# A change to a kernel

A Trainium2 kernel in Tile. Each change is traced through the code before it is run; then its result is given, and at the end why.

## The inputs

From the reference program:

~~~python
kernel_name = 'mk_adaln_d2_jaxref_r8_c41b63'
~~~

The reference program's inputs, by name, type and shape:

~~~text
L0_attn_x: float32 [8, 512, 128]
L0_attn_Wq: float32 [128, 128]
L0_attn_bq: float32 [128]
L0_attn_Aq: float32 [8, 128]
L0_attn_Bq: float32 [128, 8]
L0_attn_Wk: float32 [128, 128]
L0_attn_bk: float32 [128]
L0_attn_Ak: float32 [8, 128]
L0_attn_Bk: float32 [128, 8]
L0_attn_Wv: float32 [128, 128]
L0_attn_bv: float32 [128]
L0_attn_Av: float32 [8, 128]
L0_attn_Bv: float32 [128, 8]
L0_attn_Wo: float32 [128, 128]
L0_attn_bo: float32 [128]
L0_attn_Ao: float32 [8, 128]
L0_attn_Bo: float32 [128, 8]
L0_ffn_w_router: float32 [8, 128]
L0_ffn_W1: float32 [8, 512, 128]
L0_ffn_b1: float32 [8, 512]
L0_ffn_W2: float32 [8, 128, 512]
L0_ffn_b2: float32 [8, 128]
L0_ffn_Ws1: float32 [512, 128]
L0_ffn_bs1: float32 [512]
L0_ffn_Ws2: float32 [128, 512]
L0_ffn_bs2: float32 [128]
L0_c: float32 [8, 128]
L0_wmod: float32 [128, 768]
L1_attn_conv_w: float32 [128, 1, 4]
L1_attn_conv_b: float32 [128]
L1_attn_Win: float32 [128, 80]
L1_attn_b_in: float32 [80]
L1_attn_Wout: float32 [16, 128]
L1_attn_b_out: float32 [128]
L1_attn_A_log: float32 [16]
L1_ffn_dw_kernel: float32 [128, 1, 3]
L1_ffn_dw_bias: float32 [128]
L1_ffn_pw_w: float32 [128, 128]
L1_ffn_pw_b: float32 [128]
L1_ffn_router_w: float32 [8, 128]
L1_ffn_router_b: float32 [8]
L1_ffn_expert_w: float32 [8, 128, 128]
L1_ffn_expert_b: float32 [8, 128]
L1_ffn_out_w: float32 [128, 128]
L1_ffn_out_b: float32 [128]
L1_ffn_norm_w: float32 [128]
L1_ffn_ff_down_w: float32 [32, 128]
L1_ffn_ff_down_b: float32 [32]
L1_ffn_ff_up_w: float32 [128, 32]
L1_ffn_ff_up_b: float32 [128]
L1_c: float32 [8, 128]
L1_wmod: float32 [128, 768]
~~~

## The kernel

This version passes the check below. Parts that the changes do not touch are left out, as marked.

~~~python
import math
from contextlib import ExitStack
import concourse.bass as bass
import concourse.tile as tile
from concourse import mybir
from concourse.masks import make_identity
from concourse._compat import with_exitstack
from concourse.bass import IndirectOffsetOnAxis
FP = mybir.dt.float32
I32 = mybir.dt.int32
U32 = mybir.dt.uint32
AF = mybir.ActivationFunctionType
ALU = mybir.AluOpType
AX = mybir.AxisListType
PSUM = bass.MemoryType.PSUM
B, S, D = 8, 512, 128
P = 128
NC4 = S // P
NT = B * NC4
NE, NF = 8, 4
# ... lines 21 to 25 left out
BLK = 256
PB = (6, 2)
PC = tuple(n * NC4 for n in PB)
CAP = tuple(n * S for n in PB)
NBLK = tuple(2 * n * S // BLK + NE - 1 for n in PB)
def home(b):
    return (0, b) if b < PB[0] else (1, b - PB[0])
# ... lines 33 to 44 left out
        self.engine, self.pin = engine, pin
# ... lines 46 to 69 left out
):
    nc = tc.nc
    V, A, G, T, Q = nc.vector, nc.scalar, nc.gpsimd, nc.tensor, nc.sync
    const = ctx.enter_context(tc.tile_pool(name="const", bufs=1))
    stat = ctx.enter_context(tc.tile_pool(name="stat", bufs=4))
# ... lines 75 to 77 left out
        return const.tile(shape, FP, tag=name, name=name)
# ... lines 79 to 81 left out
    for b in range(B):
        xb = ct([P, NC4, D], f"x{b}")
        nc.sync.dma_start(out=xb, in_=x_in[b].rearrange("(c p) d -> p c d", p=P))
        xs.append(xb)
    ident = ct([P, P], "ident")
# ... lines 87 to 117 left out
    def col(name, i=0, n=1):
        a = COLS[name][0] + i
        return pc[:, a : a + n]
# ... lines 121 to 124 left out
    tri = ct([P, NE, NE], "tri")
# ... lines 126 to 128 left out
    ones = ct([P, P], "ones")
    V.memset(ones, 1.0)
    before = ct([P, P], "before")
# ... lines 132 to 158 left out
    ga_rows = ct([P, B, D], "ga_rows")
# ... lines 160 to 162 left out
    with tc.tile_pool(name="ps0", bufs=3, space=PSUM) as ps0:
# ... lines 164 to 217 left out
    def modulate(dst, pt, mod, ks, kc, b):
        A.activation(
# ... lines 220 to 222 left out
            bias=mod[:, ks, b : b + 1],
            scale=mod[:, kc, b : b + 1],
# ... lines 225 to 240 left out
    def ranks(p, pool, on):
        shape = [P, NC4, NE, NE]
        pj = p.unsqueeze(2).to_broadcast(shape)
        pe = p.unsqueeze(3).to_broadcast(shape)
        gt = pool.tile(shape, FP, tag="rk_gt", name="rk_gt", bufs=1)
        eq = pool.tile(shape, FP, tag="rk_eq", name="rk_eq", bufs=1)
        V.tensor_tensor(gt, pj, pe, ALU.is_gt)
        V.tensor_tensor(eq, pj, pe, ALU.is_equal)
        G.tensor_tensor(eq, eq, tri.unsqueeze(1).to_broadcast(shape), ALU.mult)
        on.tensor_tensor(gt, gt, eq, ALU.add)
        rk = pool.tile([P, NC4, NE], FP, tag="rk", name="rk")
        if on is V:
            V.tensor_reduce(rk, gt, AX.X, ALU.add)
        else:
            folded(rk, gt)
        return rk
    def bc8(t):
        return t.unsqueeze(2).to_broadcast([P, NC4, NE])
    def root_begin(r, var, eps, scale=None, on=None):
# ... lines 260 to 273 left out
    dram = ctx.enter_context(tc.tile_pool(name="rows", bufs=1, space=bass.MemoryType.DRAM))
    x_rows = [dram.tile([NE * CAP[h], D], FP, tag=f"x_rows{h}", name=f"x_rows{h}") for h in range(2)]
    y_rows = [dram.tile([NBLK[h] * BLK, D], FP, tag=f"y_rows{h}", name=f"y_rows{h}") for h in range(2)]
    g_rows = [dram.tile([NE, S], FP, tag=f"g_rows{b}", name=f"g_rows{b}") for b in range(B)]
# ... lines 278 to 287 left out
    pin = tc.keep_in_program_order
    V, A, G, Q = (InOrder(e, pin) for e in (V, A, G, Q))
# ... lines 290 to 292 left out
    with tc.tile_pool(name="at", bufs=2) as at, tc.tile_pool(name="sc", bufs=4, space=PSUM) as psc, tc.tile_pool(
        name="mx", bufs=2, space=PSUM
    ) as pmx:
# ... lines 296 to 303 left out
        def pair(name):
            return pmx.tile([P, 2, S], FP, tag="mx", name=name)
        def bank(name):
            return psc.tile([P, NC4, P], FP, tag="sc", name=name)
        def flat(ps):
            return ps.rearrange("p c t -> p (c t)")
# ... lines 310 to 340 left out
        def values(b):
            ht = batch[b]["ht"]
            ps = bank("pv")
# ... lines 344 to 385 left out
        def scores(t, half):
# ... lines 387 to 389 left out
            for i in range(2):
                j = 2 * half + i
                r = 32 * j
                ps = flat(bank("ps"))
                pin(
                    T.matmul(
                        ps, lhsT=kt[r : r + 32, kc * P : (kc + 1) * P], rhs=qt[r : r + 32, :], start=True, stop=True
# ... lines 397 to 405 left out
        def weigh(g, qc):
            b, m = g // 4, g % 4
            q = slice(P * qc, P * qc + P)
            ps = bank("av")
# ... lines 410 to 436 left out
        def channels_back(b):
# ... lines 438 to 443 left out
            wo = at.tile([P, D], FP, tag="wo", name="wo")
# ... lines 445 to 456 left out
        after = {}
# ... lines 458 to 496 left out
        def tokens(b, step):
# ... lines 498 to 504 left out
            elif step <= NC4:
# ... lines 506 to 508 left out
                A.activation(
# ... lines 510 to 512 left out
                    bias=chosen["nm"][:, c : c + 1],
                    scale=rs2[:, b * NC4 + c : b * NC4 + c + 1],
# ... lines 515 to 528 left out
        def route(b):
            h, j = home(b)
            hh, i4 = half[h], slice(NC4 * j, NC4 * j + NC4)
# ... lines 532 to 539 left out
        def choose(b, step):
            h, j = home(b)
            hh, i4 = half[h], slice(NC4 * j, NC4 * j + NC4)
# ... lines 543 to 549 left out
            elif step == 2:
                sm = stat.tile([P, NC4], FP, tag="sm4", name="sm4")
                V.tensor_reduce(sm, pr, AX.X, ALU.add)
                V.reciprocal(sm, sm)
                G.tensor_tensor(pr, pr, bc8(sm), ALU.mult)
            elif step == 3:
                chosen["rk"] = ranks(pr, fr, G)
            else:
                rk = chosen.pop("rk")
                sel = chosen[b] = fr.tile([P, NC4, NE], FP, tag="sel", name="sel")
                V.tensor_scalar(sel, rk, 2.0, None, ALU.is_lt)
                which = hh["which"][:, :, i4, :]
                for k in range(2):
                    V.tensor_scalar(which[:, k, :, :], rk, float(k), None, ALU.is_equal)
                G.tensor_tensor(hh["gate"][:, i4, 0:NE], sel, pr, ALU.mult)
                tmp = fr.tile([P, 2, NC4, NE], FP, tag="tmp", name="tmp")
                G.tensor_tensor(tmp, which, pr.unsqueeze(1).to_broadcast([P, 2, NC4, NE]), ALU.mult)
                folded(hh["gates"][:, :, i4], tmp)
        def place(b, step):
            h, j = home(b)
            hh, i4 = half[h], slice(NC4 * j, NC4 * j + NC4)
            if step == 0:
                sel = chosen[b]
                ps = bank("pcount")
                counts = [ps[:, k, 0 : NC4 * NE] for k in range(2)]
                for m, dst in zip((before, ones), counts):
                    pin(T.matmul(dst, lhsT=m, rhs=sel.rearrange("p c e -> p (c e)"), start=True, stop=True))
                cnt = fr.tile([P, 2, NC4 * NE], FP, tag="cnt", name="cnt")
                A.copy(cnt, ps[:, 0:2, 0 : NC4 * NE])
                chosen["cnt"] = cnt
            elif step == 1:
                cnt = chosen.pop("cnt")
                ahead, tot = (cnt[:, k, :].rearrange("p (c e) -> p e c", e=NE) for k in range(2))
                nxt = hh["next"]
# ... lines 584 to 587 left out
            else:
                inc = chosen.pop("inc")
                tmp = fr.tile([P, 2, NC4, NE], FP, tag="tmp", name="tmp")
                at_e = inc.rearrange("p e c -> p c e").unsqueeze(1).to_broadcast([P, 2, NC4, NE])
                G.tensor_tensor(tmp, hh["which"][:, :, i4, :], at_e, ALU.mult)
                folded(hh["xrows"][:, :, i4], tmp)
                ux = chosen["ux", b] = fr.tile([P, 2, NC4], U32, tag="ux", name="ux")
                G.tensor_copy(ux, hh["xrows"][:, :, i4])
        def scatter(b, n):
            h, _ = home(b)
# ... lines 598 to 608 left out
        def table(h, step):
            hh, n, j = half[h], NBLK[h], CAP[h] // BLK
            shape = [P, n, NE]
            def tt(m, name):
                return fr.tile([P, NBLK[0] * NE], FP, tag=name, name=name, bufs=1)[:, 0:m]
            if step == 0:
                own = stat.tile([P, NE], FP, tag="own", name="own")
                V.scalar_tensor_tensor(own, count[:, 0:NE], -float(CAP[h]), hh["next"], ALU.mult, ALU.add)
                cmp = tt(NE * j, "cmp").rearrange("p (e j) -> p e j", j=j)
                steps = stat.tile([P, CAP[0] // BLK], FP, tag="steps", name="steps")[:, 0:j]
                V.tensor_scalar(steps, count[:, 0:j], float(BLK), None, ALU.mult)
                V.tensor_tensor(
                    cmp,
                    own.unsqueeze(2).to_broadcast([P, NE, j]),
                    steps.unsqueeze(1).to_broadcast([P, NE, j]),
                    ALU.is_gt,
                )
                ends = stat.tile([P, NE], FP, tag="ends", name="ends")
                V.tensor_reduce(ends, cmp, AX.X, ALU.add)
                cmp = tt(NE * NE, "cmp").rearrange("p (e j) -> p e j", j=NE)
                V.tensor_tensor(cmp, ends.unsqueeze(1).to_broadcast([P, NE, NE]), tri, ALU.mult)
                ahead = stat.tile([P, NE], FP, tag="ahead", name="ahead")
                V.tensor_reduce(ahead, cmp, AX.X, ALU.add)
                V.tensor_tensor(ends, ends, ahead, ALU.add)
                V.tensor_scalar(ahead, ahead, float(BLK), None, ALU.mult)
                V.scalar_tensor_tensor(hh["shift"], count[:, 0:NE], -float(CAP[h]), ahead, ALU.mult, ALU.add)
                blocks["ends"] = ends
            elif step == 1:
                cmb = blocks["cmb"] = tt(n * NE, "cmb").rearrange("p (n e) -> p n e", e=NE)
                V.tensor_tensor(
                    cmb,
                    count[:, 0:n].unsqueeze(2).to_broadcast(shape),
                    blocks.pop("ends").unsqueeze(1).to_broadcast(shape),
# ... lines 642 to 644 left out
                V.tensor_reduce(of, cmb, AX.X, ALU.add)
                V.tensor_scalar(of, of, float(NE - 1), None, ALU.min)
                V.tensor_copy(hh["of"], of)
                V.tensor_tensor(
                    cmb, of.unsqueeze(2).to_broadcast(shape), count[:, 0:NE].unsqueeze(1).to_broadcast(shape), ALU.is_equal
                )
            elif step == 2:
                wide = tt(n * NE, "wide").rearrange("p (n e) -> p n e", e=NE)
                V.tensor_tensor(wide, blocks["cmb"], hh["shift"].unsqueeze(1).to_broadcast(shape), ALU.mult)
                row0 = tt(n, "of")
                V.tensor_reduce(row0, wide, AX.X, ALU.add)
                V.scalar_tensor_tensor(row0, count[:, 0:n], float(BLK), row0, ALU.mult, ALU.subtract)
                V.tensor_scalar(row0, row0, float(NE * CAP[h] - BLK), None, ALU.min)
                V.tensor_copy(hh["row0"], row0)
            else:
                f = step - 3
                wide = tt(n * NE, "wide").rearrange("p (n e) -> p n e", e=NE)
                b1 = col("b1", 0, NE * NF).rearrange("p (e f) -> p f e", f=NF)
                G.tensor_tensor(wide, blocks["cmb"], b1[:, f : f + 1, :].to_broadcast(shape), ALU.mult)
                folded(hh["bias"][:, :, f], wide)
        def rows_back(h):
            hh = half[h]
            shape = [P, 2, PC[h], NE]
            tmp = fr.tile([P, 2 * PC[0] * NE], FP, tag="tmph", name="tmph", bufs=1)[:, 0 : 2 * PC[h] * NE]
            tmp = tmp.rearrange("p (k c e) -> p k c e", k=2, e=NE)
            V.tensor_tensor(
                tmp, hh["which"], hh["shift"].unsqueeze(1).unsqueeze(1).to_broadcast(shape), ALU.mult
            )
            yr = stat.tile([P, 2, PC[0]], FP, tag="yr", name="yr", bufs=1)[:, :, 0 : PC[h]]
            V.tensor_reduce(yr, tmp, AX.X, ALU.add)
            V.tensor_tensor(hh["yrows"], yr, hh["xrows"], ALU.add)
        def fill(h, i, n):
            wide = x_rows[h].rearrange("(p r) d -> p (r d)", p=P).rearrange("p (k s) -> p k s", s=P)
            Q.dma_start(out=wide[:, i : i + n, :], in_=zeros.unsqueeze(1).to_broadcast([P, n, P]))
        fills = [(h, i) for h in range(2) for i in range(0, NE * CAP[h] * D // P // P, 16)]
        for k, (h, i) in enumerate(fills):
            at_slot(2 * k, lambda h=h, i=i: fill(h, i, 16))
        steps = [(tokens, i) for i in range(NC4 + 2)] + [(turn,), (route,)]
        steps += [(choose, i) for i in range(5)] + [(place, i) for i in range(3)] + [(scatter, i) for i in range(2 * NC4)]
        when_slot = (51, 54, 55, 56, 57, 58, 62, 64, 66, 68, 70, 72, 76, 78, 80, 82)
        when_slot += tuple(84 + 2 * i for i in range(2 * NC4))
        for b in range(B - 1):
            for (do, *args), s in zip(steps, when_slot):
                at_slot(32 * b + s, lambda do=do, b=b, args=args: do(b, *args))
        for i in range(TABLE):
            at_slot(32 * PB[0] + 52 + (4 * i if i < 3 else 2 * i + 6), lambda i=i: table(0, i))
        def slot(s):
# ... lines 692 to 698 left out
            for do in after.get(s, []):
                do()
# ... lines 701 to 703 left out
        def when(t, do, *args):
            events.setdefault(t, []).append(lambda: do(*args))
        def lt(shape, name, tag=None, bufs=1):
            return lw.tile(shape, FP, tag=tag or name, name=name, bufs=bufs)
        def b4(b):
            return slice(NC4 * b, NC4 * b + NC4)
        shared, turned = {}, {}
        def routed(h, i):
            def fetch(it):
                e, r = (
                    nc.values_load(
# ... lines 715 to 718 left out
                        skip_runtime_bounds_check_because="held to the last one by a minimum",
                    )
                    for name, most in (("of", NE - 1), ("row0", NE * CAP[h] - BLK))
# ... lines 722 to 724 left out
                Q.dma_start(out=it["xg"], in_=x_rows[h][bass.ds(r, BLK), :].rearrange("(c p) d -> p c d", p=P))
                it["w1"] = fr.tile([P, NF * P], FP, tag="w1b", name="w1b", bufs=3)
                Q.dma_start(out=it["w1"], in_=w1t[:, bass.ds(e, 1), :].rearrange("p o f -> p (o f)"))
            def fetch_2(it):
                it["w2"] = fr.tile([P, NF, D], FP, tag="w2b", name="w2b", bufs=3)
                Q.dma_start(
# ... lines 731 to 733 left out
            def turn_in(it):
                ps = bank("pxt")
                for c in range(2):
                    pin(T.transpose(ps[:, c, :], it["xg"][:, c, :], ident))
                it["x"] = fw.tile([P, BLK], FP, tag="xt", name="xt")
                V.tensor_copy(it["x"], flat(ps)[:, 0:BLK])
            def leave(it, py):
                yb = fw.tile([P, 2, D], FP, tag="yb", name="yb", bufs=3)
                A.copy(yb, py[:, 0:2, :])
                Q.dma_start(
                    out=y_rows[h][BLK * i : BLK * (i + 1), :].rearrange("(c p) d -> p c d", p=P), in_=yb
                )
            return {
# ... lines 747 to 751 left out
                "bias": lambda f: half[h]["bias"][:, i, f : f + 1],
            }
        def everyone(b, i):
            h, j = home(b)
            hh = half[h]
            def fetch(it):
                if i == 0:
                    turned[b] = fw.tile([P, S], FP, tag="hl", name="hl", bufs=3)
                    Q.dma_start(out=turned[b], in_=h_chan[b])
                it["w1"], it["w2"] = ws1, ws2
                it["x"] = turned[b][:, BLK * i : BLK * (i + 1)]
            def turn_in(it):
                pg = bank("pgt")
                c0 = NC4 * j + 2 * i
                for c in range(2):
                    pin(T.transpose(pg[0 : NE + 1, c, :], hh["gate"][:, c0 + c, :], ident))
                it["gt"] = fw.tile([NE + 1, BLK], FP, tag="gt", name="gt", bufs=3)
                V.tensor_copy(it["gt"], flat(pg)[0 : NE + 1, 0:BLK])
            def first(it, py):
                for c in range(2):
                    pin(
                        T.matmul(
                            py[:, c, :],
                            lhsT=it["gt"][:, c * P : (c + 1) * P],
                            rhs=b2_sb,
                            start=(c == 0),
                            stop=False,
                            skip_group_check=True,
                        )
                    )
            def leave(it, py):
                if i == 0:
                    shared[b] = lt([P, NC4, D], "sh", bufs=B)
                A.copy(shared[b][:, 2 * i : 2 * i + 2, :], py[:, 0:2, :])
            it = {
                "fetch": fetch,
                "fetch_2": lambda it: None,
                "turn_in": turn_in,
                "leave": leave,
                "bias": lambda f: col("bs1", f),
                "shared": True,
            }
            it["first"] = lambda py: first(it, py)
            return it
        def up(it):
            ph = pair("ph").rearrange("p a (b t) -> p (a b) t", t=BLK)
            for f in range(NF):
                pin(T.matmul(ph[:, f, :], lhsT=it["w1"][:, f * P : (f + 1) * P], rhs=it["x"], start=True, stop=True))
            it["hid"] = fw.tile([P, NF, BLK], FP, tag="hid", name="hid")
            for f in range(NF):
                A.activation(it["hid"][:, f, :], ph[:, f, :], AF.Gelu_apprx_tanh, bias=it["bias"](f))
        def down(it):
            py = bank("pyb")
# ... lines 805 to 819 left out
        def gather(b, n):
            c, k = n // 2, n % 2
            h, j = home(b)
            if n == 0:
                gathered[b] = lt([P, 2, NC4, D], "yg", bufs=3)
# ... lines 825 to 832 left out
        def combine(b):
            h, j = home(b)
            acc, yg = shared[b], gathered.pop(b)
# ... lines 836 to 841 left out
            V.tensor_tensor(acc, acc, sb_rows[:, b : b + 1, :].to_broadcast([P, NC4, D]), ALU.mult)
            V.tensor_tensor(xs[b], xs[b], acc, ALU.add)
            stats(xs[b], mv3, b)
        k1 = {}
        def row_tiles(src, dst):
            for b0 in range(0, B, 4):
                pg = bank("prow")
                for b in range(b0, b0 + 4):
                    pin(
                        T.matmul(
                            pg[:, b - b0, :], lhsT=src[:, b : b + 1].to_broadcast([P, P]), rhs=ident, start=True, stop=True
                        )
                    )
                A.copy(dst[b0 // 4], pg)
        def fours(rows):
            return [rows[:, b0 : b0 + 4, :] for b0 in range(0, B, 4)]
        def scaled_rows(k, c, dst):
            g = stat.tile([P, B], FP, tag="mag", name="gcol")
            V.tensor_scalar(g, mod1[:, k, :], col(c), None, ALU.mult)
            row_tiles(g, fours(dst))
        def norm_row():
            pg = bank("pnw")
            pin(T.matmul(pg[:, 0, :], lhsT=col("norm_w").to_broadcast([P, P]), rhs=ident, start=True, stop=True))
            k1["nw"] = lt([P, D], "nw")
            A.copy(k1["nw"], pg[:, 0, :])
        def states_1():
            rep = lt([16, 8, 16], "rep")
            V.tensor_copy(rep, ident[0:16, 0:16].unsqueeze(1).to_broadcast([16, 8, 16]))
            pr = flat(bank("prep"))
            pin(
                T.matmul(
                    pr[:, 0 : 6 + D], lhsT=rep.rearrange("n b m -> n (b m)"), rhs=ssm_sb, start=True, stop=True
                )
            )
            sr = k1["sr"] = lt([P, 6 + D], "sr")
            V.tensor_copy(sr, pr[:, 0 : 6 + D])
            hm = lt([P, 2], "hm")
            V.tensor_reduce(hm, ident.rearrange("p (s h n) -> p h s n", h=2, n=16), AX.XY, ALU.add)
# ... lines 880 to 889 stand in the diff
                c = slice(16 * h, 16 * h + 16)
                V.tensor_copy(wip[:, 0, h, c], win_sb[:, 0:16])
                for k in (1, 2):
                    two = win_sb[:, 32 * k - 16 : 32 * k + 16].rearrange("p (n two) -> p n two", two=2)
# ... lines 894 to 900 stand in the diff
            small = k1["small"] = lt([P, 1], "small")
            V.tensor_scalar(small, an, -A_EPS, None, ALU.is_gt)
            large = lt([P, 1], "large")
            V.tensor_scalar(large, small, -1.0, 1.0, ALU.mult, ALU.add)
            asm = k1["asm"] = lt([P, 1], "asm")
            V.tensor_mul(asm, an, small)
            inva = k1["inva"] = lt([P, 1], "inva")
# ... lines 908 to 925 stand in the diff
                V.tensor_scalar(pwk[:, t, :], l1w_sb[:, 0, :], col("dw_k", t), None, ALU.mult)
            pp = flat(bank("ppb"))
            pin(T.matmul(pp[:, 0:1], lhsT=l1w_sb[:, 0, :], rhs=col("dw_bias"), start=True, stop=True))
            pwb = k1["pwb"] = lt([P, 1], "pwb")
            V.tensor_add(pwb, pp[:, 0:1], col("pw_b"))
        held = {}
        def centre(b, mv, rs, v):
            r = rs[:, b4(b)]
            root_end(r, v)
            nm = stat.tile([P, NC4], FP, tag="nm", name="nm")
            V.scalar_tensor_tensor(nm, mv[:, b4(b), 0], -1.0, r, ALU.mult, ALU.mult)
            xh = lt([P, NC4, D], "xh", bufs=2)
            for c in range(NC4):
                A.activation(
                    xh[:, c, :], xs[b][:, c, :], AF.Identity, bias=nm[:, c : c + 1], scale=r[:, c : c + 1]
                )
            return xh
        def channels(b, xh, ks, kc, lead, tail):
            hq = lt([P, S + 2], "hq", bufs=3)
            if lead:
                G.memset(hq[:, 0:lead], 0.0)
            if tail:
                G.memset(hq[:, lead + S : lead + S + tail], 0.0)
            pt = bank("ptn")
            for c in range(NC4):
# ... lines 951 to 957 stand in the diff
            held["xh", b] = centre(b, mv3, rs3, held.pop(("v3", b)))
            G.tensor_tensor(xs[b], xs[b], gab_rows[:, b : b + 1, :].to_broadcast([P, NC4, D]), ALU.add)
        def ssm_channels(b):
            held["hp", b] = channels(b, held.pop(("xh", b)), 0, 1, 1, 1)
        def ssm_conv(b):
            hp, n = held.pop(("hp", b)), S - 1
            xc = lt([P, S], "xc", bufs=2)
            G.memset(xc[:, n:S], 0.0)
            V.tensor_scalar(xc[:, 0:n], hp[:, 0:n], col("conv_w", 0), col("conv_b"), ALU.mult, ALU.add)
            for k in range(1, 4):
                V.scalar_tensor_tensor(
                    xc[:, 0:n], hp[:, k : k + n], col("conv_w", k), xc[:, 0:n], ALU.mult, ALU.add
                )
            held["xc", b] = xc
# ... lines 972 to 1049 stand in the diff
                    T.matmul(
                        py[:, c, :], lhsT=held["ci"][r, c * P : (c + 1) * P], rhs=wo[r, :], start=True, stop=True
# ... lines 1052 to 1057 stand in the diff
            held["v4", b] = root_begin(rs4[:, b4(b)], mv4[:, b4(b), 1], 1e-5)
        def ffn_centre(b):
            held["xh", b] = centre(b, mv4, rs4, held.pop(("v4", b)))
            G.tensor_tensor(xs[b], xs[b], cb_rows[:, b : b + 1, :].to_broadcast([P, NC4, D]), ALU.add)
        def ffn_channels(b):
            held["hq", b] = channels(b, held.pop(("xh", b)), 3, 4, 2, 0)
        def ffn_pointwise(b):
            hq = held.pop(("hq", b))
            pw = flat(bank("pw"))
            for t in range(3):
                pin(T.matmul(pw, lhsT=k1["pwk"][:, t, :], rhs=hq[:, t : t + S], start=(t == 0), stop=(t == 2)))
            x1 = flat(lt([P, NC4, D], "x1", tag="sh", bufs=B))
            sl = lt([P, S], "sl", tag="xc", bufs=2)
            A.activation(sl, pw, AF.Silu, bias=k1["pwb"])
            G.tensor_tensor(x1, hq[:, 2 : S + 2], sl, ALU.add)
            x1s[b] = x1
        def ffn_logits(b):
            x1 = x1s[b]
            pl = bank("pl1")
            for c in range(NC4):
                pin(
                    T.matmul(
                        pl[:, c, 0:NE], lhsT=x1[:, c * P : (c + 1) * P], rhs=wrout_sb[:, 1, :], start=True, stop=True
                    )
                )
# ... lines 1083 to 1098 stand in the diff
        def ffn_gates_out(b):
            pg = flat(bank("pgt1"))
            for c in range(NC4):
                pin(T.transpose(pg[0:NE, c * P : (c + 1) * P], ffn[b]["gate"][:, c, :], ident))
# ... lines 1103 to 1121 stand in the diff
                pin(
                    T.matmul(
                        ffn[b]["r"][:, c, :],
                        lhsT=x[:, c * P : (c + 1) * P],
                        rhs=w,
                        start=(start and c == 0),
                        stop=stop,
                        skip_group_check=True,
                    )
                )
        def expert_in(b, e):
            pe = flat(bank("pe"))
            pin(T.matmul(pe, lhsT=l1w_sb[:, 2 + e, :], rhs=x1s[b], start=True, stop=True))
            ye = ek.tile([P, S], FP, tag="ye", name="ye", bufs=5)
            A.activation(ye, pe, AF.Silu, bias=col("eb", e))
# ... lines 1137 to 1151 stand in the diff
            f["ss"] = stat.tile([P, NC4], FP, tag="ss4", name="ss4")
            sq = ek.tile([P, D], FP, tag="sq", name="sq", bufs=1)
            for c in range(NC4):
                A.activation(sq, f["r"][:, c, :], AF.Square, accum_out=f["ss"][:, c : c + 1])
        def rms_root(b):
            f = ffn[b]
            f["rr"] = stat.tile([P, NC4], FP, tag="rr4", name="rr4")
            f["v"] = root_begin(f["rr"], f["ss"], 1e-6, 1.0 / D)
        def rms_scale(b):
            f = ffn[b]
            root_end(f["rr"], f["v"])
            h2 = f["h2"] = ek.tile([P, NC4, D], FP, tag="h2", name="h2", bufs=1)
            for c in range(NC4):
                V.scalar_tensor_tensor(h2[:, c, :], f["r"][:, c, :], f["rr"][:, c : c + 1], k1["nw"], ALU.mult, ALU.mult)
        def rms_turn(b):
            f = ffn[b]
            pt = bank("ph2")
            for c in range(NC4):
                pin(T.transpose(pt[:, c, :], f["h2"][:, c, :], ident))
            f["h2t"] = flat(lt([P, NC4, D], "h2t", tag="sh", bufs=B))
            A.copy(f["h2t"], flat(pt))
            f["diag"] = ek.tile([P, D], FP, tag="diag", name="diag", bufs=4)
            V.tensor_scalar(f["diag"], ident, mod1[:, 5, b : b + 1], None, ALU.mult)
            f["up"] = ek.tile([32, D], FP, tag="futg", name="futg", bufs=4)
            V.tensor_tensor(f["up"], fut_sb, mpads[b // 4][0:32, b % 4, :], ALU.mult)
        def ff_down(b):
            f = ffn[b]
            pf = flat(bank("pf"))
            pin(T.matmul(pf[0:32, :], lhsT=fdt_sb, rhs=f["h2t"], start=True, stop=True))
            f["ff"] = ek.tile([32, S], FP, tag="ff", name="ff", bufs=4)
            A.activation(f["ff"], pf[0:32, :], AF.Gelu, bias=fdb_sb)
        def ff_up(b):
            f = ffn[b]
            pu = bank("pu")
            for c in range(NC4):
                q = slice(c * P, (c + 1) * P)
                pin(
                    T.matmul(
                        pu[:, c, :], lhsT=f["h2t"][:, q], rhs=f["diag"], start=(c == 0), stop=False, skip_group_check=True
                    )
                )
            for c in range(NC4):
                q = slice(c * P, (c + 1) * P)
                pin(
                    T.matmul(
                        pu[:, c, :], lhsT=f["ff"][:, q], rhs=f["up"], start=False, stop=True, skip_group_check=True
                    )
                )
            V.tensor_add(xs[b], xs[b], pu)
            Q.dma_start(out=out[b].rearrange("(c p) d -> p c d", p=P), in_=xs[b])
        work = [routed(0, i) for i in range(NBLK[0])]
        work += [everyone(b, i) for b in range(B) for i in range(BLK // P)]
        work += [routed(1, i) for i in range(NBLK[1])]
        n = len(work)
        last = B - 1
        for (do, *args), t in zip(steps, (7, 9, 9, 10, 10, 11, 12, *range(13, 30))):
            when(t, do, last, *args)
        for i in range(TABLE):
            when(22 + i, table, 1, i)
        when(21, rows_back, 0)
        when(29, rows_back, 1)
        when(6, row_tiles, mod1[:, 2, :], fours(ga_rows))
        when(7, scaled_rows, 2, "b_out", gab_rows)
        when(13, row_tiles, mod0[:, 5, :], fours(sb_rows))
        when(14, scaled_rows, 5, "ff_up_b", cb_rows)
        when(10, row_tiles, mod1[:, 5, :], mpads[0:2])
        when(11, norm_row)
        when(23, states_1)
        when(26, states_2)
        when(28, pointwise)
# ... lines 1222 to 1273 stand in the diff
        LAST = 2 * STEPS + 8
        at_slot(LAST - 3, lambda: work[0]["fetch"](work[0]))
        at_slot(LAST - 2, lambda: (work[0]["fetch_2"](work[0]), work[1]["fetch"](work[1])))
        at_slot(LAST - 1, lambda: (work[1]["fetch_2"](work[1]), work[2]["fetch"](work[2])))
        for s in range(min(after), LAST):
            slot(s)
        ate_cm.__exit__(None, None, None)
        lw_cm = tc.tile_pool(name="lw", bufs=1, reuse_waits="tile")
        lw = lw_cm.__enter__()
        fw_cm = tc.tile_pool(name="fw", bufs=2, reuse_waits="tile")
        fw = fw_cm.__enter__()
        slots = iter(range(LAST, max(after) + 1))
        for i in range(-1, n + 1):
# ... lines 1287 to 1293 left out
            if 0 <= i + 1 < n:
                work[i + 1]["turn_in"](work[i + 1])
            if 0 <= i < n:
                up(work[i])
            if 0 <= i < n - 3:
                work[i + 3]["fetch"](work[i + 3])
            if i >= 1:
                down(work[i - 1])
            if 0 <= i < n - 2:
                work[i + 2]["fetch_2"](work[i + 2])
            if i < n:
                for do in events.pop(i, []):
                    do()
# ... lines 1307 to 1310 left out
        er_cm = tc.tile_pool(name="er", bufs=1, side="right", reuse_waits="tile")
        er = er_cm.__enter__()
        for t in sorted(events):
            for do in events[t]:
                do()
# ... lines 1316 to 1318 left out
def kernel(**inputs):
# ... lines 1320 to 1331 left out
    columns = {
        "bq": q("bq"), "bk": q("bk"), "bv": q("bv"), "bo": q("bo"), "bs2": f("bs2"), "conv_b": s("conv_b"),
# ... lines 1334 to 1336 left out
        "conv_w": s("conv_w").reshape(D, 4), "dw_k": g("dw_kernel").reshape(D, 3),
    }
    b_in = s("b_in")
    arrays = {
# ... lines 1341 to 1343 left out
        "lora": np.stack([q("A" + n) for n in "qkvo"] + [q("B" + n).T for n in "qkvo"], axis=1),
# ... lines 1345 to 1361 left out
    feeds, args = {}, []
    for name, v in arrays.items():
        v = np.ascontiguousarray(v)
        feeds[f"in_{name}"] = v
        args.append(nc.dram_tensor(f"in_{name}", v.shape, mybir.dt.from_np(v.dtype), kind="ExternalInput").ap())
    args.append(nc.dram_tensor("out_0", (B, S, D), FP, kind="ExternalOutput").ap())
    with tile.TileContext(nc) as tc:
        tile_adaln_two_blocks(tc, *args)
    r = run(nc, [feeds], core_ids=[0])
    return r.results[0]["out_0"]
~~~

## The check

Each version is built for the chip and then run in the instruction-level simulator with its race detector on. The run must end, and the outputs must be finite and agree with the reference within bounds. A version can fail by a data race, a semaphore race, a deadlock, NaN or inf, wrong values, a read of memory that it has not written, or a refusal by the build. The simulator fills memory that was never written with NaN and refuses most reads of bytes that still belong to an earlier tile. Tile gives a tile its slot at its first write; tiles of one tag take their slots in the order in which the code first writes them, while other ready work may be reordered; a deadlock over slots is found when the kernel is built.

## Change 1, to the kernel above

~~~diff
--- before.py
+++ after.py
@@ -880,10 +880,10 @@
             wop = k1["wop"] = lt([P, 2, D], "wop")
             for h in range(2):
                 V.tensor_scalar(wop[:, h, :], sr[:, 6:], hm[:, h : h + 1], None, ALU.mult)
-            bias = k1["bias"] = lt([P, 2, 3], "sbias")
-            V.tensor_copy(bias[:, 0, 0:1], sr[:, 1:2])
-            V.tensor_add(bias[:, 0, 1:3], sr[:, 2:5:2], sr[:, 3:6:2])
-            V.tensor_scalar(bias[:, 0, 1:3], bias[:, 0, 1:3], 0.5, None, ALU.mult)
+            bias = k1["bias"] = lt([P, 3], "sbias")
+            V.tensor_copy(bias[:, 0:1], sr[:, 1:2])
+            V.tensor_add(bias[:, 1:3], sr[:, 2:5:2], sr[:, 3:6:2])
+            V.tensor_scalar(bias[:, 1:3], bias[:, 1:3], 0.5, None, ALU.mult)
             wip = k1["wip"] = lt([P, 3, 2, 32], "wip")
             V.memset(wip, 0.0)
             for h in range(2):
@@ -894,7 +894,7 @@
                     V.tensor_add(wip[:, k, h, c], two[:, :, 0], two[:, :, 1])
                     V.tensor_scalar(wip[:, k, h, c], wip[:, k, h, c], 0.5, None, ALU.mult)
         def states_2():
-            sr, wip, bias = k1["sr"], k1["wip"], k1["bias"]
+            sr = k1["sr"]
             an = k1["an"] = lt([P, 1], "an")
             A.activation(an, sr[:, 0:1], AF.Exp)
             V.tensor_scalar(an, an, -1.0, None, ALU.mult)
@@ -908,18 +908,6 @@
             V.scalar_tensor_tensor(inva, an, large, small, ALU.mult, ALU.add)
             V.reciprocal(inva, inva)
             V.tensor_mul(inva, inva, large)
-            taps = k1["taps"] = lt([P, 4, 3, 2, 32], "taps")
-            for t in range(4):
-                V.tensor_scalar(taps[:, t, :, :, :], wip, col("conv_w", t), None, ALU.mult)
-            pb = flat(bank("pcb"))
-            for k in range(3):
-                for h in range(2):
-                    pin(
-                        T.matmul(
-                            pb[0:32, k : k + 1], lhsT=wip[:, k, h, :], rhs=col("conv_b"), start=(h == 0), stop=(h == 1)
-                        )
-                    )
-            V.tensor_add(bias[0:32, 1, :], bias[0:32, 0, :], pb[0:32, 0:3])
         def pointwise():
             pwk = k1["pwk"] = lt([P, 3, D], "pwk")
             for t in range(3):
@@ -951,7 +939,8 @@
                 pin(T.transpose(pt[:, c, :], xh[:, c, :], ident))
             modulate(hq[:, lead : lead + S], pt, mod1, ks, kc, b)
             return hq
-        PAIRS = (PB[0] // 2, PB[1] // 2)
+        GB = B // 2
+        GR = 32 * GB // 2
         def ssm_root(b):
             held["v3", b] = root_begin(rs3[:, b4(b)], mv3[:, b4(b), 1], 1e-5)
         def ssm_centre(b):
@@ -972,78 +961,66 @@
         def ssm_project(h, s):
             if s == 0:
                 for name in ("dl", "bi", "ci"):
-                    held[name] = lt([P, S], name)[0 : 32 * PAIRS[h], :]
-                    if h == 1:
-                        G.memset(held[name][:, S - 1 : S], 0.0)
-            steps, n = [], S
+                    held[name] = lt([GR, S], name)
+            ps = flat(bank("pj"))
             for i in range(2):
-                b = h * PB[0] + 2 * s + i
-                if h == 0:
-                    steps.append((k1["wip"][:, :, i, :], held.pop(("xc", b))))
-                else:
-                    n = S - 1
-                    hp = held.pop(("hp", b))
-                    steps += [(k1["taps"][:, t, :, i, :], hp[:, t : t + n]) for t in range(4)]
-            ps = flat(bank("pj"))
-            for t, (w, x) in enumerate(steps):
+                xc = held.pop(("xc", h * GB + 2 * s + i))
                 for k in range(3):
                     pin(
                         T.matmul(
-                            ps[32 * k : 32 * k + 32, 0:n],
-                            lhsT=w[:, k, :],
-                            rhs=x,
-                            start=(t == 0),
-                            stop=(t == len(steps) - 1),
+                            ps[32 * k : 32 * k + 32, :],
+                            lhsT=k1["wip"][:, k, i, :],
+                            rhs=xc,
+                            start=(i == 0),
+                            stop=(i == 1),
                         )
                     )
             for k, name in enumerate(("dl", "bi", "ci")):
-                A.copy(held[name][32 * s : 32 * s + 32, 0:n], ps[32 * k : 32 * k + 32, 0:n])
-        def both(h, do):
-            q = 32 * PAIRS[h]
-            if h == 0:
-                do(slice(0, S), k1["bias"][0:q, 0, :])
+                A.copy(held[name][32 * s : 32 * s + 32, :], ps[32 * k : 32 * k + 32, :])
+        def chained(name, tag=None):
+            held[name] = lt([GR, S], name, tag=tag)
+            return held[name]
+        def of_states(name, i=0):
+            return k1[name][0:GR, i : i + 1]
+        def chain_1(h, step):
+            dl = held["dl"]
+            if step == 0:
+                V.tensor_scalar(dl, dl, of_states("bias"), None, ALU.add)
+                u = chained("u")
+                V.scalar_tensor_tensor(u, dl, -1.0, dl, ALU.mult, ALU.min)
             else:
-                do(slice(0, S - 1), k1["bias"][0:q, 1, :])
-                do(slice(S - 1, S), k1["bias"][0:q, 0, :])
-        def chained(h, name):
-            held[name] = lt([P, S], name)[0 : 32 * PAIRS[h], :]
-            return held[name]
-        def of_states(h, name):
-            return k1[name][0 : 32 * PAIRS[h], :]
-        def chain_1(h):
-            dl = held["dl"]
-            both(h, lambda c, b: V.tensor_scalar(dl[:, c], dl[:, c], b[:, 0:1], None, ALU.add))
-            u = chained(h, "u")
-            V.scalar_tensor_tensor(u, dl, -1.0, dl, ALU.mult, ALU.min)
-            A.activation(u, u, AF.Exp)
-            A.activation(u, u, AF.Ln, bias=ones[0 : 32 * PAIRS[h], 0:1])
-        def chain_2(h):
+                u = held["u"]
+                A.activation(u, u, AF.Exp)
+                A.activation(u, u, AF.Ln, bias=ones[0:GR, 0:1])
+        def chain_2(h, step):
             dl, u = held["dl"], held["u"]
-            V.scalar_tensor_tensor(dl, dl, 0.0, u, ALU.max, ALU.add)
-            ab = chained(h, "ab")
-            A.activation(ab, dl, AF.Exp, scale=of_states(h, "an"))
-            da = chained(h, "da")
-            G.tensor_scalar(da, dl, of_states(h, "asm"), None, ALU.mult)
-            ts = chained(h, "ts")
-            G.tensor_scalar(ts, da, 1.0 / 6.0, 0.5, ALU.mult, ALU.add)
-            G.tensor_tensor(ts, ts, da, ALU.mult)
-            G.tensor_scalar(ts, ts, 1.0, of_states(h, "small"), ALU.add, ALU.mult)
+            if step == 0:
+                V.scalar_tensor_tensor(dl, dl, 0.0, u, ALU.max, ALU.add)
+                da = chained("da")
+                G.tensor_scalar(da, dl, of_states("asm"), None, ALU.mult)
+                ts = chained("ts")
+                G.tensor_scalar(ts, da, 1.0 / 6.0, 0.5, ALU.mult, ALU.add)
+                G.tensor_tensor(ts, ts, da, ALU.mult)
+                G.tensor_scalar(ts, ts, 1.0, of_states("small"), ALU.add, ALU.mult)
+            else:
+                A.activation(chained("ab"), dl, AF.Exp, scale=of_states("an"))
         def chain_3(h):
-            bs = chained(h, "bs")
-            V.tensor_scalar(bs, held["ab"], -1.0, of_states(h, "inva"), ALU.add, ALU.mult)
+            bs = chained("bs", "da")
+            V.tensor_scalar(bs, held["ab"], -1.0, of_states("inva"), ALU.add, ALU.mult)
             V.tensor_add(bs, bs, held["ts"])
-            bi = held["bi"]
-            both(h, lambda c, b: V.scalar_tensor_tensor(bs[:, c], bi[:, c], b[:, 1:2], bs[:, c], ALU.add, ALU.mult))
+            V.scalar_tensor_tensor(bs, held["bi"], of_states("bias", 1), bs, ALU.add, ALU.mult)
         def chain_4(h):
-            hh = held["u"]
+            hh, ci = held["u"], held["ci"]
             V.tensor_tensor_scan(hh, held["ab"], held["bs"], 0.0, ALU.mult, ALU.add)
-            ci = held["ci"]
-            both(h, lambda c, b: V.scalar_tensor_tensor(ci[:, c], ci[:, c], b[:, 2:3], hh[:, c], ALU.add, ALU.mult))
+            V.scalar_tensor_tensor(ci, ci, of_states("bias", 2), hh, ALU.add, ALU.mult)
+        def out_weights(h):
+            for b in range(h * GB, h * GB + GB):
+                r = slice(32 * (b % GB // 2), 32 * (b % GB // 2) + 32)
+                wo = held["wo", b] = lt([P, D], "wo1", bufs=GB)
+                G.tensor_tensor(wo[r, :], k1["wop"][r, b % 2, :], ga_rows[r, b, :], ALU.mult)
         def ssm_out(b):
-            h, j = home(b)
-            r = slice(32 * (j // 2), 32 * (j // 2) + 32)
-            wo = lt([P, D], "wo1", bufs=2)
-            V.tensor_tensor(wo[r, :], k1["wop"][r, j % 2, :], ga_rows[r, b, :], ALU.mult)
+            r = slice(32 * (b % GB // 2), 32 * (b % GB // 2) + 32)
+            wo = held.pop(("wo", b))
             py = bank("py1")
             for c in range(NC4):
                 pin(
@@ -1052,6 +1029,7 @@
                     )
                 )
             V.tensor_add(xs[b], xs[b], py)
+        def ssm_stats(b):
             stats(xs[b], mv4, b)
         x1s, ffn = {}, {}
         def ffn_root(b):
@@ -1083,16 +1061,31 @@
             lg = stat.tile([P, NC4, NE], FP, tag="prob", name="lg")
             V.tensor_tensor(lg, pl[:, :, 0:NE], rb_sb.unsqueeze(1).to_broadcast([P, NC4, NE]), ALU.add)
             ffn[b] = {"lg": lg}
-        def ffn_gates(b):
+        def ffn_ranks(b):
+            lg = ffn[b]["lg"]
+            shape = [P, NC4, NE, NE]
+            pj, pe = lg.unsqueeze(2).to_broadcast(shape), lg.unsqueeze(3).to_broadcast(shape)
+            gt = ffn[b]["gt"] = lw.tile(shape, FP, tag="rk_gt", name="rk_gt", bufs=2)
+            eq = ffn[b]["eq"] = lw.tile(shape, FP, tag="rk_eq", name="rk_eq", bufs=2)
+            V.tensor_tensor(eq, pj, pe, ALU.is_equal)
+            G.tensor_tensor(eq, eq, tri.unsqueeze(1).to_broadcast(shape), ALU.mult)
+            V.tensor_tensor(gt, pj, pe, ALU.is_gt)
+        def ffn_chosen(b):
             f = ffn[b]
-            lg = f["lg"]
-            rk = ranks(lg, lw, V)
-            z = stat.tile([P, NC4, NE], FP, tag="ex", name="z")
+            lg, gt = f["lg"], f.pop("gt")
+            V.tensor_tensor(gt, gt, f.pop("eq"), ALU.add)
+            rk = f["rk"] = lt([P, NC4, NE], "rk", bufs=4)
+            V.tensor_reduce(rk, gt, AX.X, ALU.add)
+            z = f["z"] = lt([P, NC4, NE], "z", bufs=4)
             V.scalar_tensor_tensor(z, rk, 2.0, lg, ALU.is_lt, ALU.mult)
             sm = stat.tile([P, NC4], FP, tag="sm4", name="sm4")
             V.tensor_reduce(sm, z, AX.X, ALU.add)
             V.scalar_tensor_tensor(z, lg, 2.0, bc8(sm), ALU.mult, ALU.subtract)
-            A.activation(z, z, AF.Tanh, scale=0.5)
+        def ffn_tanh(b):
+            A.activation(ffn[b]["z"], ffn[b]["z"], AF.Tanh, scale=0.5)
+        def ffn_gates(b):
+            f = ffn[b]
+            z, rk = f.pop("z"), f.pop("rk")
             V.tensor_scalar(z, z, 1.0, 0.5, ALU.add, ALU.mult)
             gate = f["gate"] = stat.tile([P, NC4, NE], FP, tag="gate1", name="gate1")
             V.scalar_tensor_tensor(gate, rk, 2.0, z, ALU.is_lt, ALU.mult)
@@ -1103,19 +1096,17 @@
             gt = lt([NE, S], "gt1", bufs=2)
             A.copy(gt, pg[0:NE, :])
             Q.dma_start(out=g_rows[b], in_=gt)
-        def ffn_spread(b):
-            ffn[b]["g"] = []
-            for i in range(0, NE, 2):
-                gb = er.tile([P, 2, S], FP, tag="gb", name="gb", bufs=5)
-                Q.dma_start(out=gb, in_=g_rows[b][i : i + 2, :].partition_broadcast(P))
-                ffn[b]["g"].append(gb)
-        def sums_on_pool(b):
-            return b >= 3
+        def ffn_spread(b, i):
+            g = ffn[b].setdefault("g", [])
+            gb = er.tile([P, 2, S], FP, tag="gb", name="gb", bufs=5)
+            Q.dma_start(out=gb, in_=g_rows[b][2 * i : 2 * i + 2, :].partition_broadcast(P))
+            g.append(gb)
+        def sums_before(b):
+            return b < B - 1
         def ffn_residual(b):
             f = ffn[b]
             xb = ek.tile([P, S], FP, tag="x1b", name="x1b", bufs=2)
             A.activation(xb, x1s[b], AF.Identity, bias=col("out_b"))
-            f["r"] = pair("r").rearrange("p a (c d) -> p (a c) d", d=D)[:, 0:NC4, :]
             f["xb"] = xb
         def add_up(b, x, w, start, stop):
             for c in range(NC4):
@@ -1137,15 +1128,22 @@
             ffn[b]["ye", e] = ye
         def expert_gate(b, e):
             f = ffn[b]
-            t = f["t", e] = er.tile([P, S], FP, tag="t", name="t", bufs=4)
+            t = f["t", e] = er.tile([P, S], FP, tag="t", name="t", bufs=5)
             V.tensor_tensor(t, f.pop(("ye", e)), f["g"][e // 2][:, e % 2, :], ALU.mult)
-            if e % 2 == 1 and sums_on_pool(b):
-                G.tensor_tensor(t, f.pop(("t", e - 1)), t, ALU.add)
+            if sums_before(b):
+                n = 1
+                while n < 4 and (e + 1) % (2 * n) == 0:
+                    G.tensor_tensor(t, f.pop(("t", e - n)), t, ALU.add)
+                    n *= 2
+        def all_eight(b):
+            V.tensor_tensor(ffn[b]["t", NE - 1], ffn[b].pop(("t", 3)), ffn[b]["t", NE - 1], ALU.add)
+        def sum_begin(b):
+            f = ffn[b]
+            f["r"] = pair("r").rearrange("p a (c d) -> p (a c) d", d=D)[:, 0:NC4, :]
+            add_up(b, f.pop("xb"), ident, True, False)
         def expert_sum(b, e):
             f = ffn[b]
-            if e == 0:
-                add_up(b, f.pop("xb"), ident, True, False)
-            if ("t", e) in f and (e % 2 == 1 or not sums_on_pool(b)):
+            if ("t", e) in f:
                 add_up(b, f.pop(("t", e)), l1w_sb[:, 1, :], False, e == NE - 1)
         def rms_squares(b):
             f = ffn[b]
@@ -1222,52 +1220,60 @@
         t0 = NBLK[0] + 1
         for k in range(2 * PC[0]):
             when(t0 + (3 * k) // 10, gather, k // 8, k % 8)
-        for b, t in enumerate((36, 38, 41, 43, 46, 48)):
-            when(t, combine, b)
-            when(t + 1, ssm_root, b)
-            when(t + 2, ssm_centre, b)
-            when(t + 3, ssm_channels, b)
-            when(t + 4, ssm_conv, b)
-            if b % 2:
-                when(t + 5, ssm_project, 0, b // 2)
-        for i, do in enumerate((chain_1, chain_2, chain_3, chain_4)):
-            when(54 + i, do, 0)
-        lead_in = (ffn_root, ffn_centre, ffn_channels, ffn_pointwise, ffn_logits, ffn_gates, ffn_gates_out)
-        for b in range(PB[0]):
-            t = 58 + b // 2
-            when(t, ssm_out, b)
-            for i, do in enumerate(lead_in):
-                when(t + 1 + i + (b // 2 if i > 3 else 0), do, b)
+        normal = (combine, ssm_root, ssm_centre, ssm_channels, ssm_conv)
+        lead_in = (
+            (0, ssm_out), (1, ssm_stats), (2, ffn_root), (3, ffn_centre), (4, ffn_channels), (5, ffn_pointwise),
+            (7, ffn_logits), (8, ffn_ranks), (9, ffn_chosen), (10, ffn_tanh), (11, ffn_gates), (12, ffn_gates_out),
+        )
+        def chain(h, t, every):
+            for i, (do, *args) in enumerate(((chain_1, 0), (chain_1, 1), (chain_2, 0), (chain_2, 1), (chain_3,), (chain_4,))):
+                when(t + every * i, do, h, *args)
+        for b, t in enumerate((36, 38, 40, 42, 45, 47)):
+            for i, do in enumerate(normal):
+                when(t + i, do, b)
+        when(44, ssm_project, 0, 0)
+        when(47, ssm_project, 0, 1)
+        when(40, out_weights, 0)
+        chain(0, 48, 1)
+        when(55, ssm_project, 1, 0)
+        for b in range(GB):
+            for i, do in lead_in:
+                when(54 + b // 2 + i, do, b)
         for k in range(2 * PC[1]):
-            when(n + 1 + k, gather, PB[0] + k // 8, k % 8)
-        for b, t in ((6, n + 11), (7, n + 20)):
-            when(t, combine, b)
-            when(t + 1, ssm_root, b)
-            when(t + 2, ssm_centre, b)
-            when(t + 4, ssm_channels, b)
-        when(n + 27, ssm_project, 1, 0)
-        for i, do in enumerate((chain_1, chain_2, chain_3, chain_4)):
-            when(n + 28 + 2 * i, do, 1)
-        for b in range(PB[0], B):
-            t = n + 36 + 2 * (b - PB[0])
-            when(t, ssm_out, b)
-            for i, do in enumerate(lead_in):
-                when(t + 1 + i, do, b)
-        base = [n + 3 + NE * b for b in range(B)]
+            when(n + 1 + k // 2, gather, PB[0] + k // 8, k % 8)
+        for b, t in ((6, n + 6), (7, n + 10)):
+            for i, do in enumerate(normal):
+                when(t + i, do, b)
+        when(n + 5, out_weights, 1)
+        when(n + 16, ssm_project, 1, 1)
+        chain(1, n + 17, 1)
+        for b in range(GB, B):
+            for i, do in lead_in:
+                when(n + 23 + (0, 1, 5, 9)[b - GB] + i, do, b)
+        base = [n + 4 + NE * b for b in range(B)]
         for b in range(B):
             t = base[b]
-            when(max(t - 3, n + 3), ffn_spread, b)
+            for i in range(NE // 2):
+                when(max(t - 3 + 2 * i, n), ffn_spread, b, i)
+            when(t - 1, ffn_residual, b)
             for e in range(NE):
-                if e == 0:
-                    when(t, ffn_residual, b)
                 when(t + e, expert_in, b, e)
                 when(t + e + 2, expert_gate, b, e)
-                when(t + e + 4, expert_sum, b, e)
-            when(t + 12, rms_squares, b)
-            when(t + 13, rms_root, b)
-            when(t + 14, rms_scale, b)
-            when(t + 16, rms_turn, b)
-        for bs, t in ((range(4), base[3] + 18), (range(4, 7), base[6] + 17), ((7,), base[7] + 17)):
+            if sums_before(b):
+                when(t + 11, all_eight, b)
+                when(t + 13, sum_begin, b)
+                when(t + 13, expert_sum, b, NE - 1)
+                late = 14
+            else:
+                when(t + 2, sum_begin, b)
+                for e in range(NE):
+                    when(t + e + 4, expert_sum, b, e)
+                late = 12
+            when(t + late, rms_squares, b)
+            when(t + late + 1, rms_root, b)
+            when(t + late + 2, rms_scale, b)
+            when(t + late + 4, rms_turn, b)
+        for bs, t in ((range(4), base[3] + 20), (range(4, 7), base[6] + 20), ((7,), base[7] + 18)):
             for b in bs:
                 when(t, ff_down, b)
                 when(t + 1 + (b - bs[0]), ff_up, b)
~~~

### Trace

1. Hunks in order, no judgement.
 - `states_1`: `sbias` goes from [P,2,3] to [P,3].
 - `states_2`: drops `taps`, the `pcb` bank and the bias second row.
 - Constants: `PAIRS` becomes `GB = 4`, `GR = 32*4//2 = 64`.
 - `ssm_project`, `chain_1..4`: both groups now use the convolution path. `dl`, `bi`, `ci` become [64,S] tiles, one slot per tag; `bs` shares tag `da`.
 - `out_weights` is new (`wo1`, 4 slots, on G). `ssm_out` reads `held["wo", b]` and `held["ci"]`; `ssm_stats` is split off.
 - `ffn_ranks`, `ffn_chosen`, `ffn_tanh`, `ffn_gates`: the old gate function in four parts, with `rk_gt`/`rk_eq` 2 slots and `rk`/`z` 4 slots.
 - `ffn_spread(b, i)`: one DMA of two rows of `g_rows[b]` into `gb` (5 slots).
 - Expert sums: tree on G, `t` 5 slots, `all_eight`, `sum_begin`.
 - Schedule: all times rewritten.

2. Time constants. `NBLK[0]` = 2*6*512//256 + 7 = 31 and `NBLK[1]` = 8 + 7 = 15. `everyone` gives 8*2 = 16, so n = 62. `when` appends to a list per time. The work loop pops the list for i < n, and the rest run in sorted order after `er` opens. Within one time, registration order decides.

3. Bias. `states_1` writes columns 0 and 1:3 of `sbias`, and `of_states("bias", i)` reads columns 0, 1 and 2 on rows 0:64. The names `wip` and `bias` leave `states_2`, and no printed line of the new version reads `taps`. `wop` comes from time 23 and `inva` from 26. All are written well before 48, so this closes.

4. `xc`, two slots. For b = 0, 1, 2, 3 the starts are 36, 38, 40, 42, so `ssm_conv` runs at 40, 42, 44, 46. `ssm_project(0,0)` is at 44, registered after the normals. So `ssm_conv(2)` stands before the project that frees batch 0's slot. Does that lock? The memset on G waits for matmuls on T. Those need `wip`, `xc` of 0 and 1, and a `pj` bank whose earlier users precede time 44's `ssm_conv(2)`. Between the two stands only `ssm_centre(3)`, which has no T work. The A copies of `pj` may wait behind `ssm_centre(3)`, but the slot release needs only the matmuls. No cycle shows. Project (0,1) at 47 precedes `ssm_conv(4)` at 49, and project (1,0) at 55 follows `ssm_conv(5)` at 51.

5. `ci`, one slot, looked up by name. Group 0: s=0 at 44 allocates and writes rows 0:32; s=1 at 47 writes rows 32:64. `chain(0, 48, 1)` runs 48 to 53, and `chain_4` at 53 updates `ci` in place. `ssm_out` is at 54 + b//2: batches 0 and 1 at 54, batches 2 and 3 at 55. `ssm_project(1,0)` is also at 55. Which comes first there? `when(55, ssm_project, 1, 0)` stands above `for b in range(GB):`, so the project's entry is earlier in the list.

6. Following that. At 55 the project executes `held[name] = lt([GR, S], name)` for `dl`, `bi`, `ci`, replacing `held["ci"]`. With s = 0 it writes `held[name][32 * s : 32 * s + 32, :]`, that is rows 0:32 of the new tile. Then `ssm_out(2)` takes `r = slice(32 * (2 % 4 // 2), ...)` = 32:64 and reads `lhsT=held["ci"][r, ...]`. The name now means group 1's tile. Rows 32:64 of it are first written by `ssm_project(1,1)` at n+16 = 78. So `ssm_out(2)` and `ssm_out(3)` read rows that this tile has not written, in a slot where the previous `ci` lived. Could the framework bind the read to the old tile? The closure looks up `held["ci"]` when it runs, so no. This read is faulty on every schedule, since program order itself puts the write after it.

7. `g_rows`. `ffn_gates_out(0)` is at 54 + 0 + 12 = 66, and its DMA `Q.dma_start(out=g_rows[b], in_=gt)` is the only printed writer. `base[0]` = n + 4 = 66. `ffn_spread(0, i)` is at max(66 - 3 + 2i, 62) = 63, 65, 67, 69. `ffn[0]` exists from `ffn_logits` at 61, so the Python lookup works. But i = 0 and i = 1 read `g_rows[0]` at 63 and 65, ahead of the write at 66. A dependency drawn from program order would make the write wait for the read, not the reverse. The old schedule had gates out at 58+1+6 = 65 and spread at n+3 = 65, registered later, which ordered them. Now the DRAM rows are read before any write.

8. The same place for later batches. b = 1: spread from 71, gates at 66, ordered. b = 2 and 3: gates at 67, spread from 79, ordered. b = 4: `ffn_gates_out` at n+23+0+12 = n+35, spread from n+36-3 = n+33. So i = 0 reads early again, while i = 1 at n+35 follows the gates by registration. A second instance.

9. `wo1`. `out_weights(0)` at 40 takes four slots, popped by 55. `out_weights(1)` at n+5 = 67 reuses them. G writes `wo[r, :]` from `wop` and `ga_rows`, all SBUF, with equal start partitions. Closes.

10. `bs` in the `da` slot. `da` is read by the `ts` operations in `chain_2` step 0; `bs` is first written in `chain_3`, two times later, and `ab` is written between. `da` has no reader after. Closes.

11. `t`, five slots. For one batch, after expert 3 the sum sits in `t3`; expert 5 leaves `t5`, then `t6` and `t7` join, so four are live at the peak. `t3` is consumed by `all_eight` at t+11, and `t7` by `expert_sum` at t+13. The next batch's `t0` is at t+10, with `t3` and `t7` live: three. No deadlock over slots there. `rk`/`z` hold four batches and are popped in `ffn_gates`; the G tensors are all SBUF.

12. Weighing. Two certain order faults stand. At time 55 rows 32:64 of the fresh `ci` are read by `ssm_out(2)` before being written. At 63, `g_rows[0]` is read before its gates go out. Both are reads of memory not yet written or holding an earlier tile's data, and the `ci` one is met first. The `xc` order in step 4 is the only deadlock suspicion and it closed. The forecast is failure by such a read; a NaN downstream or a build-time complaint about the same read is the lesser alternative.

Verdict before the run: it reads memory that it has not written, or goes out of bounds (chance of passing: 4 in 100).

### Result

The version read memory that it had not written, or went out of bounds.

~~~text
RuntimeError: Attempt to read data for sbuf tensor ci_10579 (id: 1454) accessed memory that's potentially conflicting with
  - ci_9963 (line 707, id: 1362)
~~~

## Trying a fix

Steps 5 and 6: `ci_10579` is likely the second group's tile, read by `ssm_out(2)`; `ci_9963` (line 707) is likely the first group's. The second `ci` must start after `ssm_out(3)`. Steps 7 and 8 leave early `g_rows` reads for batches 0 and 4; these move too.

~~~diff
--- before.py
+++ after.py
@@ -1236,5 +1236,5 @@
         when(40, out_weights, 0)
         chain(0, 48, 1)
-        when(55, ssm_project, 1, 0)
+        when(56, ssm_project, 1, 0)
         for b in range(GB):
             for i, do in lead_in:
@@ -1255,5 +1255,5 @@
             t = base[b]
             for i in range(NE // 2):
-                when(max(t - 3 + 2 * i, n), ffn_spread, b, i)
+                when(max(t - 3 + 2 * i, t if b % GB == 0 else n), ffn_spread, b, i)
             when(t - 1, ffn_residual, b)
             for e in range(NE):
~~~

At 56 both readers of the first `ci` have been written, and `xc` is next taken at 59. Spreads of batch 0 go to 66, 66, 67, 69 behind the gates registered at 66; those of batch 4 start at n + 36, behind n + 35. Their first users stand at 68 and n + 38, and five `gb` slots suffice. The remaining risk is a third fault among the many new times, perhaps in left-out lines; passing is likelier than not. Chance of passing: 80 in 100.

The patched version passed the check.

The run confirms that the patched version passes; it was not run on a chip. The patch cures both order faults, though no run tested the `ffn_spread` hunk alone. "both readers of the first `ci`" is wrong: there are four `ssm_out` calls that read it, `ssm_out(0)` to `ssm_out(3)`, two of them at 55. The project starts one time later, and some spreads lose lead. The move of batch 4's second spread from n + 35 to n + 36 was not needed for its order behind the gates.

## Why change 1 failed

The deciding rule is the simulator's: it refuses most reads of bytes that still belong to an earlier tile, and it refused this one. Before the change `ssm_project(1, 0)` stood at n + 27, far behind group 0's `ssm_out` calls at 58 to 60, so the name `ci` was rebound after its last reader.

For this read a chip would likely not be harmed (not run). The single slot keeps group 0's finished rows 32:64. The Trainium skill's page on TensorE says matmuls start and complete in program order, and the matmuls of `ssm_out(0)` already waited for `chain_4`, which writes all of `ci`.

The trace in hindsight. The forecast was right. Step 6, from the list order found in step 5, decided it. Step 1's "all times rewritten" is too wide: the first half's `gather` calls, `states_1` at 23 and `states_2` at 26, for example, keep their times.

Step 3 and step 7 rest on printed lines alone for the readers of `taps` and the writers of `g_rows`.

The second fault, the early `g_rows` reads of steps 7 and 8, was not reached by the failing run. A chip would read unwritten DRAM there (not run). The patched version lacks it: batch 0's spreads start at 66, registered behind its gates, and batch 4's at n + 36, against gates at n + 35.

Step 4's deadlock doubt is settled: the patched version keeps `ssm_conv(2)` and `ssm_project(0, 0)` at 44 and builds.

To carry over. When a rescheduled kernel reaches a tile through a dictionary name, place the rebinding of the name and every reader of the old tile by time and, within one time, by registration order, and check that no such reader comes after the rebinding. For each DRAM write, check in the same way that no read that needs its data comes before it.
